# A change to a kernel

A Trainium2 kernel in raw Bass. Each change is traced through the code before it is run; then its result is given, and at the end why.

## The inputs

From the reference program:

~~~python
kernel_name = 'mk_gnn_preln_d2_gnn_r8_f8fe67'
~~~

The reference program's inputs, by name, type and shape:

~~~text
x: float32 [6250, 256]
src: int32 [100000]
dst: int32 [100000]
edge_type_2: int32 [100000]
L0_gnn_mask_embed: float32 [256]
L0_gnn_Wl: float32 [3, 256, 256]
L0_gnn_Wr: float32 [3, 256, 256]
L0_gnn_b: float32 [3, 256]
L0_gnn_gamma: float32 [3, 256]
L0_gnn_beta: float32 [3, 256]
L0_gnn_rmean: float32 [3, 256]
L0_gnn_rvar: float32 [3, 256]
L1_gnn_W_rel: float32 [2, 256, 256]
L1_gnn_b_rel: float32 [2, 256]
L1_gnn_W_ih: float32 [1024, 256]
L1_gnn_b_ih: float32 [1024]
L1_gnn_b_hh: float32 [1024]
L1_gnn_W1: float32 [128, 256]
L1_gnn_b1: float32 [128]
L1_gnn_W2: float32 [128, 128]
L1_gnn_b2: float32 [128]
L1_gnn_W3: float32 [256, 128]
L1_gnn_b3: float32 [256]
~~~

## The kernel

This version passes the check below. Parts that the changes do not touch are left out, as marked.

~~~python
from contextlib import ExitStack
import concourse.bass as bass
from concourse import mybir
F32 = mybir.dt.float32
I32 = mybir.dt.int32
ALU = mybir.AluOpType
ACT = mybir.ActivationFunctionType
N, E, D = 6250, 100000, 256
P = 128
KD = D // P
TN = 125
TILES = N // TN
EP, EC = 125, E // 125
GROUP = 16
HALF = GROUP // 2
CHUNKS = -(-(E // P + TILES) // GROUP) * GROUP
GROUPS = CHUNKS // GROUP
BLOCKS = -(-CHUNKS // P)
CP = BLOCKS * P
LEAD = GROUPS - TILES
W = D + 1
CROW = CP // 2
PS = 4
LAYERS = 3
EPS = 1e-5
SRC_BITS = 13
DST_SHIFT, REL_SHIFT = SRC_BITS, 2 * SRC_BITS
BIG = float(1 << 20)
XB = 5
assert TN * TILES == N and EP * EC == E and CHUNKS * P >= E + TILES * P and LEAD >= 1
HOOKS = {0: (3, 6), 2: (2, 4, 8, 10, 13), 3: (2, 4, 8, 10, 12)}
def gnn(nc, x, src, dst, rel, mask_embed, Wl, Wr, b, gamma, beta, rmean, rvar,
        WrelT, b_rel, WihT, b_ih, b_hh, W1T, b1, W2T, b2, W3T, b3, out):
    ctx = ExitStack()
    with ctx:
        ctx.enter_context(nc.allow_non_contiguous_dma(reason="bias columns and row ends: a few elements"))
        def sb(name, shape, dt=F32):
            return ctx.enter_context(nc.sbuf_tensor(name, shape, dt))
        def sem(name):
            return ctx.enter_context(nc.semaphore(name))
        rec_dram = nc.dram_tensor("rec_dram", (E + P,), I32, kind="Internal").ap()
        slot_dram = nc.dram_tensor("slot_dram", (CP * P,), I32, kind="Internal").ap()
        H = [nc.dram_tensor(f"h{i}_dram", (N, D), F32, kind="Internal").ap() for i in range(LAYERS)]
        X1 = nc.dram_tensor("x1_dram", (N, D), F32, kind="Internal").ap()
        MSG = nc.dram_tensor("msg_dram", (2 * N, D), F32, kind="Internal").ap()
        ident = sb("ident", [P, P])
        ones = sb("ones", [P, P])
        tri = sb("tri", [P, P])
        node_iota = sb("node_iota", [P, TN])
        slot_iota = sb("slot_iota", [P, P])
        chunk_iota = sb("chunk_iota", [TILES, CP])
        chunk_start = sb("chunk_start", [P, BLOCKS])
        bound = sb("bound", [P, TILES + 1])
        tile_p = sb("tile_p", [TILES, 4])
        eps_col = sb("eps_col", [P, 1])
        wl = sb("wl", [P, LAYERS, KD, D])
        wr = sb("wr", [P, LAYERS, KD, D])
        bn = sb("bn", [P, 2, LAYERS * D])
        bnrow = sb("bnrow", [1, 3, LAYERS * D])
        wrel = sb("wrel", [P, 2, KD, D])
# ... lines 61 to 69 left out
        idx0 = sb("idx0", [P, CP], I32)
        idx1 = sb("idx1", [P, CP], I32)
        dloc = sb("dloc", [P, CP])
        keep = sb("keep", [P, CP])
        toff = sb("toff", [1, CP], I32)
        flags = sb("flags", [1, 2], I32)
        acc = sb("acc", [P, TILES * W])
        rows = sb("rows", [P, GROUP, W])
        onehot = sb("onehot", [P, GROUP, TN])
        idx_st = sb("idx_st", [P, GROUP], I32)
        deg = sb("deg", [P, 2])
        aggn = sb("aggn", [P, D])
        ht = sb("ht", [P, D])
        xt = sb("xt", [P, D])
        tT = sb("tT", [P, 4, TN])
        hn = sb("hn", [P, D])
        x1t = sb("x1t", [P, D])
        stat = sb("stat", [P, 12])
        y1 = sb("y1", [P, 4, TN])
        msg = sb("msg", [P, 2, D])
        gate = sb("gate", [P, 6, TN])
        cell = sb("cell", [P, 2, 2, TN])
# ... lines 92 to 102 left out
        tl = sb("tl", [TILES, 8])
# ... lines 104 to 118 left out
        belong = acc[0:TILES, 0:CP]
# ... lines 120 to 140 left out
        weights.append((bihc[:, 0, :], b_ih.rearrange("(c p) -> p c", p=P)))
        weights.append((bihc[:, 1, :], b_hh.rearrange("(c p) -> p c", p=P)))
        weights.append((w1[:, :, :], W1T.rearrange("(k p) n -> p k n", p=P)))
        weights.append((w2[:, :], W2T))
        weights.append((w3[:, :], W3T))
        weights.append((b12[:, 0:1], b1.rearrange("(p a) -> p a", a=1)))
        weights.append((b12[:, 1:2], b2.rearrange("(p a) -> p a", a=1)))
        weights.append((b3r[0:1, :], b3.rearrange("(a d) -> a d", a=1)))
        N_WTS = len(weights)
        N_CONST = 16
        def bank(name):
            return ctx.enter_context(nc.psum_tensor(name, [P, 512], F32))
        ps = [bank(f"ps{i}") for i in range(PS)]
        pA, pB, pC, pD = bank("pA"), bank("pB"), bank("pC"), bank("pD")
        s_const = sem("s_const")
        s_wts = sem("s_wts")
        s_edges = sem("s_edges")
# ... lines 158 to 191 left out
        s_hot = sem("s_hot")
        s_sum = sem("s_sum")
        s_acc0 = sem("s_acc0")
        s_acc = sem("s_acc")
        def dense_sems(n):
            names = ("loaded", "xloaded", "deg", "res", "scaled", "tr", "trc", "z", "new", "stored", "stored2",
                     "var", "sd", "rstd", "norm", "trh", "trhc", "y1", "y1c", "y2", "y2c",
                     "gates", "gatec", "cell", "cellt", "hid", "w1", "w1c", "w2", "w2c")
            return {k: sem(f"s_{n}_{k}") for k in names}
        S_IN = dense_sems("in")
        S_LATE = dense_sems("late")
        block = ctx.enter_context(nc.Block())
        BASE = {L: L * TILES for L in range(LAYERS + 1)}
        def sp_dense(sp, L, t, S):
            rw = bass.ds(t * TN, TN)
            n = BASE[L]
            if L < LAYERS:
                sp.dma_start(ht[0:TN, :], H[L][rw, :]).then_inc(S["loaded"], 16)
            else:
                sp.dma_start(xt[0:TN, :], X1[rw, :]).then_inc(S["loaded"], 16)
            if L == LAYERS - 1:
                sp.dma_start(xt[0:TN, :], x[rw, :]).then_inc(S["xloaded"], 16)
            if L < LAYERS - 1:
                sp.wait_ge(S["new"], t + (n + 1))
                sp.dma_start(H[L + 1][rw, :], hn[0:TN, :]).then_inc(S["stored"], 16)
                sp.wait_ge(S["stored"], t * 16 + 16 * (n + 1))
            elif L == LAYERS - 1:
                sp.wait_ge(S["new"], t + (n + 1))
                sp.dma_start(X1[rw, :], x1t[0:TN, :]).then_inc(S["stored"], 16)
                sp.wait_ge(S["y2c"], t + 1)
                sp.wait_ge(S["stored"], t * 16 + 16 * (n + 1))
                sp.dma_start(MSG.rearrange("(r n) d -> n r d", r=2)[rw, :, :], msg[0:TN, :, :])\
                    .then_inc(S["stored2"], 16)
                sp.wait_ge(S["stored2"], t * 16 + 16)
            else:
                sp.wait_ge(S["new"], t + (n + 1))
                sp.dma_start(out[rw, :], hn[0:TN, :]).then_inc(S["stored"], 16)
                sp.wait_ge(S["stored"], t * 16 + 16 * (n + 1))
        def dve_scale(v, L, t, S):
            n = BASE[L]
            a = acc[0:TN, bass.ds(t * W, D)]
            if L < LAYERS:
                v.tensor_scalar(deg[0:TN, 0:1], acc[0:TN, bass.ds(t * W + D, 1)], 1.0, None, ALU.max)\
                    .then_inc(S["deg"], 1)
                v.wait_ge(S["deg"], t * 2 + (2 * n + 1))
                v.reciprocal(deg[0:TN, 1:2], deg[0:TN, 0:1]).then_inc(S["deg"], 1)
                v.wait_ge(S["deg"], t * 2 + (2 * n + 2))
                v.tensor_scalar(aggn[0:TN, :], a, deg[0:TN, 1:2], None, ALU.mult)\
                    .then_inc(S["scaled"], 1)
            else:
                v.tensor_copy(aggn[0:TN, :], a).then_inc(S["scaled"], 1)
        def dve_new(v, L, t, S):
            n = BASE[L]
            v.wait_ge(S["z"], t + (n + 1))
            v.wait_ge(S["loaded"], t * 16 + 16 * (n + 1))
            if L < LAYERS - 1:
                v.scalar_tensor_tensor(hn[0:TN, :], pB[0:TN, 0:D], 0.0, ht[0:TN, :], ALU.max, ALU.add)\
                    .then_inc(S["new"], 1)
            elif L == LAYERS - 1:
                v.tensor_tensor(x1t[0:TN, :], pB[0:TN, 0:D], ht[0:TN, :], ALU.add)\
                    .then_inc(S["res"], 1)
                v.wait_ge(S["res"], t + 1)
                v.wait_ge(S["xloaded"], t * 16 + 16)
                v.tensor_tensor(x1t[0:TN, :], x1t[0:TN, :], xt[0:TN, :], ALU.add)\
                    .then_inc(S["new"], 1)
                v.wait_ge(S["new"], t + (n + 1))
                v.bn_stats(stat[0:TN, 0:6], x1t[0:TN, :]).then_inc(S["var"], 1)
                v.wait_ge(S["var"], t * 2 + 1)
                v.sem_inc(s_held_v, 1)
                v.bn_aggr(stat[0:TN, 6:8], stat[0:TN, 0:6]).then_inc(S["var"], 1)
            else:
                v.tensor_tensor(hn[0:TN, :], pB[0:TN, 0:D], xt[0:TN, :], ALU.add)\
                    .then_inc(S["new"], 1)
        def dve_norm(v, t, S):
            v.wait_ge(S["sd"], t + 1)
            v.reciprocal(stat[0:TN, 9:10], stat[0:TN, 8:9]).then_inc(S["rstd"], 1)
            v.wait_ge(S["rstd"], t + 1)
            v.tensor_scalar(hn[0:TN, :], x1t[0:TN, :], stat[0:TN, 6:7], stat[0:TN, 9:10],
                            ALU.subtract, ALU.mult).then_inc(S["norm"], 1)
        def dve_cell(v, t, S):
            v.wait_ge(S["gatec"], t + 1)
            v.tensor_tensor(cell[:, 0, :, :], gate[:, 0:2, :], gate[:, 2:4, :], ALU.mult)\
                .then_inc(S["cell"], 1)
            v.wait_ge(S["cellt"], t + 1)
            v.tensor_tensor(cell[:, 0, :, :], gate[:, 4:6, :], cell[:, 1, :, :], ALU.mult)\
                .then_inc(S["hid"], 1)
        def act_turned(a, L, t, S):
            a.wait_ge(S["tr"], t + (BASE[L] + 1))
            k = 4 if L < LAYERS else 2
            a.copy(tT[:, 0:k, :], pA[:, 0:k * TN].rearrange("p (k n) -> p k n", k=k)).then_inc(S["trc"], 1)
        def act_sd(a, t, S):
            a.wait_ge(S["var"], t * 2 + 2)
            a.activation(stat[0:TN, 8:9], stat[0:TN, 7:8], ACT.Sqrt, bias=eps_col[0:TN, :])\
                .then_inc(S["sd"], 1)
        def act_turned_h(a, t, S):
            a.wait_ge(S["trh"], t + 1)
            a.activation(tT[:, 0:2, :], pA[:, 0:2 * TN].rearrange("p (k n) -> p k n", k=2), ACT.Relu)\
                .then_inc(S["trhc"], 1)
        def act_y1(a, t, S):
            a.wait_ge(S["y1"], t + 1)
            for q in range(4):
                i = a.activation(y1[:, q, :], pC[:, q * TN:(q + 1) * TN], ACT.Relu,
                                 bias=brelc[:, q // 2, q % 2:q % 2 + 1])
            i.then_inc(S["y1c"], 1)
        def act_y2(a, t, S):
            a.wait_ge(S["y2"], t + 1)
            a.activation(msg[0:TN, :, :], pD[0:TN, :].rearrange("p (r d) -> p r d", r=2), ACT.Relu)\
                .then_inc(S["y2c"], 1)
        def act_gates(a, t, S):
            a.wait_ge(S["gates"], t + 1)
            for q, (c, f) in enumerate(((0, ACT.Sigmoid), (1, ACT.Sigmoid), (4, ACT.Tanh),
                                        (5, ACT.Tanh), (6, ACT.Sigmoid), (7, ACT.Sigmoid))):
                p = pB[:, q * TN:(q + 1) * TN] if q < 4 else pC[:, (q - 4) * TN:(q - 3) * TN]
                i = a.activation(gate[:, q, :], p, f, bias=bihc[:, 0, c:c + 1])
            i.then_inc(S["gatec"], 1)
            a.wait_ge(S["cell"], t + 1)
            a.activation(cell[:, 1, :, :], cell[:, 0, :, :], ACT.Tanh).then_inc(S["cellt"], 1)
        def act_mlp(a, t, S, k):
            a.wait_ge(S[f"w{k}"], t + 1)
            a.activation(z12[:, k - 1, :], pD[:, (k - 1) * P:(k - 1) * P + TN], ACT.Relu,
                         bias=b12[:, k - 1:k]).then_inc(S[f"w{k}c"], 1)
        def pe_turn(pe, L, t, S):
            n = BASE[L]
            pe.wait_ge(S["scaled"], t + (n + 1))
            if L < LAYERS:
                pe.wait_ge(S["loaded"], t * 16 + 16 * (n + 1))
            for k in range(4 if L < LAYERS else 2):
                frm = aggn if k < 2 else ht
                i = pe.transpose(pA[:, k * TN:(k + 1) * TN], frm[0:TN, (k % 2) * P:(k % 2 + 1) * P],
                                 ident[0:TN, 0:TN])
            i.then_inc(S["tr"], 1)
        def pe_z(pe, L, t, S):
            pe.wait_ge(S["trc"], t + (BASE[L] + 1))
            for k in range(4):
                w = (wl if k < 2 else wr)[:, L, k % 2, :]
                pe.matmul(pB[0:TN, 0:D], tT[:, k, :], w, start=(k == 0), stop=False)
            pe.matmul(pB[0:TN, 0:D], ones[0:1, 0:TN], bnrow[0:1, 0, L * D:(L + 1) * D],
                      start=False, stop=True).then_inc(S["z"], 1)
        def pe_turn_h(pe, t, S):
            pe.wait_ge(S["norm"], t + 1)
            for k in range(2):
                i = pe.transpose(pA[:, k * TN:(k + 1) * TN], hn[0:TN, k * P:(k + 1) * P], ident[0:TN, 0:TN])
            i.then_inc(S["trh"], 1)
        def pe_y1(pe, t, S):
            pe.wait_ge(S["trhc"], t + 1)
            for q in range(4):
                r, m = q // 2, q % 2
                for k in range(2):
                    i = pe.matmul(pC[:, q * TN:(q + 1) * TN], wrel[:, r, k, m * P:(m + 1) * P],
                                  tT[:, k, :], start=(k == 0), stop=(k == 1))
            i.then_inc(S["y1"], 1)
        def pe_y2(pe, t, S):
            pe.wait_ge(S["y1c"], t + 1)
            for r in range(2):
                o = pD[0:TN, r * D:(r + 1) * D]
                for k in range(2):
                    pe.matmul(o, y1[:, 2 * r + k, :], wrel[:, r, k, :], start=(k == 0), stop=False)
                i = pe.matmul(o, ones[0:1, 0:TN], brelr[0:1, r, :], start=False, stop=True)
            i.then_inc(S["y2"], 1)
        def pe_gates(pe, t, S):
            pe.wait_ge(S["trc"], t + (BASE[LAYERS] + 1))
            for q, c in enumerate((0, 1, 4, 5, 6, 7)):
                o = pB[:, q * TN:(q + 1) * TN] if q < 4 else pC[:, (q - 4) * TN:(q - 3) * TN]
                for k in range(2):
                    i = pe.matmul(o, wih[:, k, c * P:(c + 1) * P], tT[:, k, :],
                                  start=(k == 0), stop=(k == 1))
            i.then_inc(S["gates"], 1)
        def pe_w1(pe, t, S):
            pe.wait_ge(S["hid"], t + 1)
            for k in range(2):
                i = pe.matmul(pD[:, 0:TN], w1[:, k, :], cell[:, 0, k, :], start=(k == 0), stop=(k == 1))
            i.then_inc(S["w1"], 1)
        def pe_w2(pe, t, S):
            pe.wait_ge(S["w1c"], t + 1)
            pe.matmul(pD[:, P:P + TN], w2[:, :], z12[:, 0, :], start=True, stop=True).then_inc(S["w2"], 1)
        def pe_w3(pe, t, S):
            pe.wait_ge(S["w2c"], t + 1)
            pe.matmul(pB[0:TN, 0:D], z12[:, 1, :], w3[:, :], start=True, stop=False)
            pe.matmul(pB[0:TN, 0:D], ones[0:1, 0:TN], b3r[0:1, :], start=False, stop=True)\
                .then_inc(S["z"], 1)
        def pe_stages(pe, L, t, S):
            if L < LAYERS - 1:
                return [lambda: pe_turn(pe, L, t, S), lambda: pe_z(pe, L, t, S)]
            if L == LAYERS - 1:
                return [lambda: pe_turn(pe, L, t, S), lambda: pe_z(pe, L, t, S),
                        lambda: pe_turn_h(pe, t, S), lambda: pe_y1(pe, t, S), lambda: pe_y2(pe, t, S)]
            return [lambda: pe_turn(pe, L, t, S), lambda: pe_gates(pe, t, S),
                    lambda: pe_w1(pe, t, S), lambda: pe_w2(pe, t, S), lambda: pe_w3(pe, t, S)]
        def hooks(L):
            return HOOKS[0 if L < LAYERS - 1 else L]
        @block.sync
        def _(sp):
            sp.dma_start(e_dst[:, :], dst.rearrange("(p c) -> p c", c=EC)).then_inc(s_edges, 16)
            sp.dma_start(e_next[0:EP - 1, :], dst.rearrange("(p c) -> p c", c=EC)[1:EP, 0:1])\
                .then_inc(s_edges, 16)
            sp.dma_start(e_src[:, :], src.rearrange("(p c) -> p c", c=EC)).then_inc(s_edges, 16)
            sp.dma_start(e_rel[:, :], rel.rearrange("(p c) -> p c", c=EC)).then_inc(s_edges, 16)
            xv = x.rearrange("(q t p) d -> q p t d", p=TN, t=XB)
            hv = H[0].rearrange("(q t p) d -> q p t d", p=TN, t=XB)
            for q in range(TILES // XB):
                if q >= 2:
                    sp.wait_ge(s_h0[q % 2], 16 * (q // 2))
                sp.dma_start(xs[:, q % 2, :, :], xv[q, :, :, :]).then_inc(s_x[q % 2], 16)
                if q >= 1:
                    sp.wait_ge(s_lnh, q)
                    sp.dma_start(hv[q - 1, :, :, :], xs[:, (q - 1) % 2, :, :])\
                        .then_inc(s_h0[(q - 1) % 2], 16)
            q = TILES // XB
            sp.wait_ge(s_lnh, q)
            sp.dma_start(hv[q - 1, :, :, :], xs[:, (q - 1) % 2, :, :]).then_inc(s_h0[(q - 1) % 2], 16)
            for k in range(2):
                sp.wait_ge(s_h0[k], 16 * (q // 2))
            sp.dma_start(H[0][0:1, :], mask_embed.rearrange("(a d) -> a d", a=1)).then_inc(s_mask, 16)
            sp.wait_ge(s_mask, 16)
            sp.wait_ge(s_rec, 1)
            sp.dma_start(rec_dram[0:E].rearrange("(p c) -> p c", c=EC), e_rec[:, :]).then_inc(s_rec_out, 16)
            sp.dma_start(rec_dram[E:E + P].rearrange("(a d) -> a d", a=1), zero_i[0:1, :])\
                .then_inc(s_rec_out, 16)
            sp.wait_ge(s_rec_out, 32)
            sp.wait_ge(s_flags, 1)
            unsorted = sp.value_load(flags[0:1, 0:1], min_val=0, max_val=1)
            late = sp.value_load(flags[0:1, 1:2], min_val=0, max_val=1)
            with sp.If(unsorted > 0):
                sv = slot_dram.rearrange("(j p c) -> j p c", p=P, c=P)
                for j in range(BLOCKS):
                    sp.dma_start(sv[j, :, :], zero_i[:, :]).then_inc(s_fill, 16)
                sp.wait_ge(s_fill, 16 * BLOCKS)
                sp.wait_ge(s_scat_all, 1)
                sp.dma_start(blk[:, :, :], slot_dram.rearrange("(j p c) -> p j c", p=P, c=P))\
                    .then_inc(s_blk, 16)
                sp.wait_ge(s_blk, 16)
            for L in range(LAYERS + 1):
                with sp.Fori(0, TILES) as t:
                    sp_dense(sp, L, t, S_IN)
                    sp.sem_inc(s_held_s, 1)
                with sp.If(late > 0):
                    with sp.Fori(0, TILES) as t:
                        sp_dense(sp, L, t, S_LATE)
                        sp.sem_inc(s_held_s, 1)
        @block.gpsimd
        def _(g):
            g.memset(ones[:, :], 1.0).then_inc(s_const, 1)
            g.memset(ident[:, :], 0.0).then_inc(s_const, 1)
            g.memset(eps_col[:, :], EPS).then_inc(s_const, 1)
            g.memset(zero_i[:, :], 0).then_inc(s_const, 1)
            g.memset(tile_p[:, 3:4], 0.0).then_inc(s_const, 1)
            g.wait_ge(s_const, 5)
            g.affine_select(out=ident[:, :], in_=ident[:, :], compare_op=ALU.not_equal, fill=1.0, base=0,
                            pattern=[[-1, P]], channel_multiplier=1).then_inc(s_const, 1)
            g.affine_select(out=tri[:, :], in_=ones[:, :], compare_op=ALU.is_gt, fill=0.0, base=0,
                            pattern=[[1, P]], channel_multiplier=-1).then_inc(s_const, 1)
            g.affine_select(out=tile_p[:, 3:4], in_=tile_p[:, 3:4], compare_op=ALU.not_equal, fill=BIG,
                            base=-(TILES - 1), pattern=[[0, 1]], channel_multiplier=1).then_inc(s_const, 1)
            def iota(ap, pattern, base, cm):
                g.iota(ap, pattern=pattern, base=base, channel_multiplier=cm,
                       allow_small_or_imprecise_dtypes=True).then_inc(s_const, 1)
            iota(bound[:, :], [[TN, TILES + 1]], 0, 0)
            iota(node_iota[:, :], [[1, TN]], 0, 0)
            iota(slot_iota[:, :], [[1, P]], 0, 0)
            iota(chunk_iota[:, :], [[1, CP]], 0, 0)
            iota(chunk_start[:, :], [[P * P, BLOCKS]], 0, P)
            iota(tile_p[:, 0:1], [[0, 1]], 0, TN)
            iota(tile_p[:, 1:2], [[0, 1]], 0, W)
            iota(tile_p[:, 2:3], [[0, 1]], GROUP * LEAD, GROUP)
            g.memset(rows[:, :, :], 1.0).then_inc(s_sum, GROUP)
            g.wait_ge(s_flags, 1)
            unsorted = g.value_load(flags[0:1, 0:1], min_val=0, max_val=1)
            late = g.value_load(flags[0:1, 1:2], min_val=0, max_val=1)
            with g.If(unsorted > 0):
                g.wait_ge(s_fill, 16 * BLOCKS)
                with g.Fori(0, EC // 8) as c:
                    g.wait_ge(s_stage, c * 2 + 2)
                    g.sem_inc(s_held_g, 1)
                    for k in range(8):
                        g.indirect_dma_start(
                            slot_dram.rearrange("(n a) -> n a", a=1),
                            bass.IndirectOffsetOnAxis(st_pos[:, k:k + 1], 0),
                            st_rec[:, k:k + 1], None).then_inc(s_scat, 16)
                    g.wait_ge(s_scat, c * 128 + 128)
                    g.nop().then_inc(s_posr, 1)
# ... lines 472 to 481 left out
            for L in range(LAYERS + 1):
                if L > 0:
                    g.wait_ge(S_IN["stored"], 16 * BASE[L])
                    if L == LAYERS:
                        g.wait_ge(S_IN["stored2"], 16 * TILES)
                    with g.If(late > 0):
                        g.wait_ge(S_LATE["stored"], 16 * BASE[L])
                        if L == LAYERS:
                            g.wait_ge(S_LATE["stored2"], 16 * TILES)
                table = H[L] if L < LAYERS else MSG
                with g.Fori(0, GROUPS) as i:
                    for u in range(GROUP):
                        if u % HALF == 0:
                            g.wait_ge(s_idx, i * 2 + (L * (2 * GROUPS + 1) + u // HALF + 1))
                            g.sem_inc(s_held_g, 1)
                        g.indirect_dma_start(rows[:, u, 0:D], None, table,
# ... lines 498 to 500 left out
        def _(a):
# ... lines 502 to 505 left out
            a.wait_ge(s_wts, 16 * N_WTS)
            a.wait_ge(s_const, N_CONST)
            a.activation(bn[:, 0, :], bn[:, 0, :], ACT.Sqrt, bias=eps_col[:, :]).then_inc(s_bnsq, 1)
            for q in range(TILES // XB):
# ... lines 510 to 520 left out
            with a.If(unsorted > 0):
                a.wait_ge(s_pos, 1)
                with a.Fori(0, EC // 8) as c:
                    a.wait_ge(s_posr, c + 1)
                    a.copy(st_pos[:, :], pos_i[:, bass.ds(c * 8, 8)]).then_inc(s_stage, 1)
                    a.copy(st_rec[:, :], e_rec[:, bass.ds(c * 8, 8)]).then_inc(s_stage, 1)
            a.wait_ge(s_table, 1)
            for L in range(LAYERS + 1):
                idx = idx0 if L < LAYERS else idx1
                def stage(i, h, L=L, idx=idx):
                    a.wait_ge(s_sum, i * GROUP + (L * CHUNKS + (h + 1) * HALF))
                    a.copy(idx_st[:, h * HALF:(h + 1) * HALF],
                           idx[:, bass.ds(i * GROUP + h * HALF, HALF)]).then_inc(s_idx, 1)
                def early(t, S):
                    act_turned(a, L, t, S)
                    if L == LAYERS - 1:
                        act_sd(a, t, S)
                    if L == LAYERS:
                        act_gates(a, t, S)
                def late_part(t, S):
                    if L == LAYERS - 1:
                        act_turned_h(a, t, S)
                        act_y1(a, t, S)
                        act_y2(a, t, S)
                    if L == LAYERS:
                        act_mlp(a, t, S, 1)
                        act_mlp(a, t, S, 2)
                a.wait_ge(s_sum, L * CHUNKS + GROUP)
                if L > 0:
                    a.wait_ge(s_idx, L * (2 * GROUPS + 1))
                stage(0, 0)
                for i in range(LEAD):
# ... lines 553 to 564 left out
        def _(v):
            dv = 0
            def step(i):
                nonlocal dv
                i.then_inc(s_dv, 1)
                dv += 1
            def own():
                v.wait_ge(s_dv, dv)
            v.wait_ge(s_const, N_CONST)
            step(v.memset(cntb[:, 0:1], 0.0))
            step(v.memset(cntb[:, TILES:TILES + 1], float(EC)))
# ... lines 576 to 608 left out
            own()
            v.tensor_scalar(tl[:, 3:4], tli[:, 0:1], 1.0, None, ALU.max).then_inc(s_chunks, 1)
            v.wait_ge(s_pe, 2)
            step(v.tensor_copy(tl[:, 4:5], pA[0:TILES, 4:5]))
            own()
            step(v.tensor_tensor(tl[:, 5:6], tl[:, 4:5], tl[:, 3:4], ALU.add))
            step(v.scalar_tensor_tensor(vals[:, 1:2], tl[:, 4:5], -float(P), tl[:, 0:1], ALU.mult, ALU.add))
            step(v.tensor_copy(vals[:, 0:1], tile_p[:, 0:1]))
            step(v.tensor_copy(vals[:, 2:3], tl[:, 1:2]))
            step(v.tensor_scalar(first[:, :], chunk_iota[:, :], tl[:, 4:5], None, ALU.is_equal))
            own()
            step(v.tensor_tensor(tl[:, 6:7], tl[:, 5:6], tile_p[:, 2:3], ALU.is_gt))
            step(v.tensor_tensor(tl[:, 7:8], tl[:, 5:6], tile_p[:, 3:4], ALU.add))
            own()
            step(v.tensor_scalar(belong[:, :], chunk_iota[:, :], tl[:, 7:8], None, ALU.is_lt))
            own()
            v.scalar_tensor_tensor(belong[:, :], chunk_iota[:, :], tl[:, 4:5], belong[:, :],
                                   ALU.is_ge, ALU.mult).then_inc(s_chunks, 1)
            v.wait_ge(s_pe, 3)
            step(v.tensor_copy(info[:, :, :], pA[:, 0:3 * BLOCKS].rearrange("p (j c) -> p j c", c=3)))
            step(v.tensor_scalar(flags[0:1, 1:2], pA[0:1, 32:33], 0.0, None, ALU.is_gt))
            step(v.tensor_copy(flagf[0:1, 0:2], pA[0:1, 34:36]))
            own()
            step(v.tensor_tensor(flagf[0:1, 2:3], flagf[0:1, 0:1], flagf[0:1, 1:2], ALU.add))
            step(v.tensor_tensor(info[:, :, 1], info[:, :, 1], chunk_start[:, :], ALU.add))
            own()
            v.tensor_scalar(flags[0:1, 0:1], flagf[0:1, 2:3], 0.0, None, ALU.is_gt).then_inc(s_dv, 1)
            dv += 1
            step(v.tensor_tensor(info[:, :, 2], info[:, :, 2], info[:, :, 1], ALU.subtract))
            step(v.tensor_scalar(run_start[:, :], info[:, :, 1], float(E), None, ALU.min))
            own()
            v.nop().then_inc(s_flags, 1)
            for h in range(2):
                step(v.tensor_copy(toff[0:1, h * CROW:(h + 1) * CROW], (pB, pC)[h][0:1, 0:CROW]))
                step(v.tensor_scalar(keep[:, h * CROW:(h + 1) * CROW], (ps[0], ps[1])[h][:, 0:CROW], -1.0, 1.0,
                                     ALU.mult, ALU.add))
            v.wait_ge(s_bnsq, 1)
            step(v.reciprocal(bn[:, 0, :], bn[:, 0, :]))
            own()
            step(v.tensor_tensor(bn[:, 1, :], bn[:, 1, :], bn[:, 0, :], ALU.mult))
            step(v.tensor_tensor(bnrow[0:1, 0, :], bnrow[0:1, 0, :], bnrow[0:1, 1, :], ALU.subtract))
            own()
            step(v.tensor_tensor(bnrow[0:1, 0, :], bnrow[0:1, 0, :], bn[0:1, 1, :], ALU.mult))
# ... lines 652 to 658 left out
            for q in range(TILES // XB):
# ... lines 660 to 669 left out
                v.scalar_tensor_tensor(lnm[:, q % 2, :, 0:1], lnm[:, q % 2, :, 0:1], -1.0,
                                       lnm[:, q % 2, :, 2:3], ALU.mult, ALU.mult).then_inc(s_lnr, 1)
            v.wait_ge(s_dv, dv)
            unsorted = v.value_load(flags[0:1, 0:1], min_val=0, max_val=1)
            late = v.value_load(flags[0:1, 1:2], min_val=0, max_val=1)
            v.wait_ge(s_lnh, TILES // XB)
            with v.If(unsorted > 0):
# ... lines 677 to 681 left out
                v.wait_ge(s_scan_pe, 1)
                v.tensor_scalar(slot0[:, :], pA[0:EP, 0:TILES], -1.0, None, ALU.add).then_inc(s_scan, 1)
                v.wait_ge(s_scan, 4)
                with v.Fori(0, TILES) as t:
# ... lines 686 to 688 left out
                    v.scalar_tensor_tensor(e_tmp[:, :], e_f[:, :], bound[0:EP, bass.ds(t + 1, 1)],
                                           e_tmp[:, :], ALU.is_lt, ALU.mult).then_inc(s_scan, 1)
                    v.wait_ge(s_scan, t * 5 + 6)
                    v.tensor_tensor_scan(e_scan[:, :], ones[0:EP, 0:1].to_broadcast([EP, EC]), e_tmp[:, :],
                                         slot0[:, bass.ds(t, 1)], ALU.mult, ALU.add).then_inc(s_scan, 1)
                    v.wait_ge(s_scan, t * 5 + 7)
                    v.tensor_tensor(e_scan[:, :], e_scan[:, :], e_tmp[:, :], ALU.mult).then_inc(s_scan, 1)
                    v.wait_ge(s_scan, t * 5 + 8)
                    v.tensor_tensor(pos_f[:, :], pos_f[:, :], e_scan[:, :], ALU.add).then_inc(s_scan, 1)
                    v.wait_ge(s_scan, t * 5 + 9)
                v.tensor_copy(pos_i[:, :], pos_f[:, :]).then_inc(s_pos, 1)
# ... lines 700 to 727 left out
                    dv += 1
            v.wait_ge(s_dv, dv)
            v.nop().then_inc(s_table, 1)
            v.nop().then_inc(s_acc0, PS)
            v.nop().then_inc(s_acc, PS)
            for L in range(LAYERS + 1):
                def chunk_head(i, L=L):
                    _, offs = nc.values_load_multi_w_load_instructions(
                        toff[0:1, bass.ds(i * GROUP, GROUP)], engines=(mybir.EngineType.DVE,),
                        min_val=0, max_val=(TILES - 1) * W,
                        skip_runtime_bounds_check_because="the table is made of offsets of tiles")
                    for h in range(2):
                        v.wait_ge(s_sum, i * GROUP + (L * CHUNKS + (h + 1) * HALF))
                        v.tensor_tensor(
                            onehot[:, h * HALF:(h + 1) * HALF, :],
                            node_iota[:, :].unsqueeze(1).to_broadcast([P, HALF, TN]),
                            dloc[:, bass.ds(i * GROUP + h * HALF, HALF)].unsqueeze(2)
                            .to_broadcast([P, HALF, TN]), ALU.is_equal).then_inc(s_hot, 1)
                    return offs
                def add(i, u, offs, L=L):
                    v.wait_ge(s_sum, i * GROUP + (L * CHUNKS + GROUP + u + 1))
                    for s_part, c0, c1 in ((s_acc0, 0, P), (s_acc, P, W)):
                        v.wait_ge(s_part, i * GROUP + (L * CHUNKS + PS + u))
                        a = acc[0:TN, bass.ds(offs[u] + c0, c1 - c0)]
                        v.scalar_tensor_tensor(a, a, keep[0:TN, bass.ds(i * GROUP + u, 1)],
                                               ps[u % PS][0:TN, c0:c1], ALU.mult, ALU.add)\
                            .then_inc(s_part, 1)
                def stages(t, S, L=L):
                    out_ = [lambda: dve_new(v, L, t, S)]
                    if L == LAYERS - 1:
                        out_.append(lambda: dve_norm(v, t, S))
                    if L == LAYERS:
                        out_.insert(0, lambda: dve_cell(v, t, S))
                    return out_
                at = {0: (8,), 2: (6, 7), 3: (7, 14)}[0 if L < LAYERS - 1 else L]
                with v.Fori(0, LEAD) as i:
                    offs = chunk_head(i)
                    for u in range(GROUP):
                        add(i, u, offs)
                with v.Fori(0, TILES) as t:
                    i = t + LEAD
                    v.wait_ge(s_acc0, i * GROUP + (L * CHUNKS + PS))
                    v.wait_ge(s_acc, i * GROUP + (L * CHUNKS + PS))
                    dve_scale(v, L, t, S_IN)
                    offs = chunk_head(i)
                    todo = stages(t, S_IN)
                    for u in range(GROUP):
                        add(i, u, offs)
                        if u in at:
                            todo[at.index(u)]()
                with v.If(late > 0):
                    v.wait_ge(s_acc0, (L + 1) * CHUNKS + PS)
                    v.wait_ge(s_acc, (L + 1) * CHUNKS + PS)
                    with v.Fori(0, TILES) as t:
                        dve_scale(v, L, t, S_LATE)
                        for s in stages(t, S_LATE):
                            s()
        @block.tensor
        def _(pe):
            pe.wait_ge(s_float, 2)
            pe.matmul(pA[0:TILES, 0:1], cntb[:, 0:TILES], ones[0:EP, 0:1], start=True, stop=True)
            pe.matmul(pA[0:TILES, 1:2], cntb[:, 1:TILES + 1], ones[0:EP, 0:1], start=True, stop=True)\
                .then_inc(s_pe, 1)
            pe.wait_ge(s_chunks, 1)
            pe.matmul(pA[0:TILES, 4:5], tri[0:TILES, 0:TILES], tl[:, 3:4], start=True, stop=True)\
                .then_inc(s_pe, 1)
            pe.wait_ge(s_chunks, 2)
            for j in range(BLOCKS):
                pe.matmul(pA[:, 3 * j:3 * j + 3], belong[:, j * P:(j + 1) * P], vals[:, :],
                          start=True, stop=True)
            pe.matmul(pA[:, 32:33], ones[0:TILES, :], tl[:, 6:7], start=True, stop=True)
            pe.matmul(pA[:, 34:36], ones[0:EP, :], bad[:, 0:2], start=True, stop=True)
            for h in range(2):
                c = slice(h * CROW, (h + 1) * CROW)
                pe.matmul((pB, pC)[h][0:1, 0:CROW], tile_p[:, 1:2], belong[:, c], start=True, stop=True)
                i = pe.matmul(ps[h][:, 0:CROW], ones[0:TILES, :], first[:, c], start=True, stop=True)
            i.then_inc(s_pe, 1)
            pe.wait_ge(s_flags, 1)
            unsorted = pe.value_load(flags[0:1, 0:1], min_val=0, max_val=1)
            late = pe.value_load(flags[0:1, 1:2], min_val=0, max_val=1)
            with pe.If(unsorted > 0):
                pe.wait_ge(s_scan, 3)
                pe.matmul(pA[0:EP, 0:TILES], tri[0:EP, 0:EP], ncnt[:, :], start=True, stop=False)
                pe.matmul(pA[0:EP, 0:TILES], ones[0:TILES, 0:EP], diag[:, :], start=False, stop=True)\
                    .then_inc(s_scan_pe, 1)
            pe.wait_ge(s_wts, 16 * N_WTS)
            pe.wait_ge(s_unp, 1)
            n = 0
            for k in range(3):
                for h in range(2):
                    c0, c1 = 512 * h, min(512 * (h + 1), CP)
                    for c in range(c0, c1, P):
                        i = pe.transpose((ps + [pA, pB])[n][:, c - c0:c - c0 + P], u_f[:, k, c:c + P],
                                         ident[:, :])
                    i.then_inc(s_turn, 1)
                    n += 1
            pe.wait_ge(s_table, 1)
            for L in range(LAYERS + 1):
                def product(i, u, L=L):
                    if u % HALF == 0:
                        pe.wait_ge(s_hot, i * 2 + (L * 2 * GROUPS + u // HALF + 1))
                    pe.wait_ge(s_rows[u], i * 16 + 16 * (L * GROUPS + 1))
                    pe.wait_ge(s_acc, i * GROUP + (L * CHUNKS + u + 1))
                    pe.matmul(ps[u % PS][0:TN, 0:W], onehot[:, u, :], rows[:, u, :], start=True, stop=True)\
                        .then_inc(s_sum, 1)
                with pe.Fori(0, LEAD) as i:
                    for u in range(GROUP):
                        product(i, u)
                with pe.Fori(0, TILES) as t:
                    todo = pe_stages(pe, L, t, S_IN)
                    for u in range(GROUP):
                        product(t + LEAD, u)
                        if u in hooks(L):
                            todo[hooks(L).index(u)]()
                with pe.If(late > 0):
                    with pe.Fori(0, TILES) as t:
                        for s in pe_stages(pe, L, t, S_LATE):
                            s()
_NAMES = ["x", "src", "dst", "edge_type_2", "L0_gnn_mask_embed", "L0_gnn_Wl", "L0_gnn_Wr", "L0_gnn_b",
          "L0_gnn_gamma", "L0_gnn_beta", "L0_gnn_rmean", "L0_gnn_rvar", "L1_gnn_W_rel", "L1_gnn_b_rel",
          "L1_gnn_W_ih", "L1_gnn_b_ih", "L1_gnn_b_hh", "L1_gnn_W1", "L1_gnn_b1", "L1_gnn_W2", "L1_gnn_b2",
          "L1_gnn_W3", "L1_gnn_b3"]
_TURNED = ("L1_gnn_W_rel", "L1_gnn_W_ih", "L1_gnn_W1", "L1_gnn_W2", "L1_gnn_W3")
def kernel(**inputs):
# ... lines 852 to 857 left out
    for name in _NAMES:
# ... lines 859 to 863 left out
        args.append(nc.dram_tensor(f"in_{name}_dram", a.shape, _mybir.dt.from_np(a.dtype),
                                   kind="ExternalInput").ap())
    args.append(nc.dram_tensor("out_0_dram", (N, D), _mybir.dt.float32, kind="ExternalOutput").ap())
# ... lines 867 to 870 left out
~~~

## The check

Each version is built for the chip and then run in the instruction-level simulator with its race detector on. The run must end, and the outputs must be finite and agree with the reference within bounds. A version can fail by a data race, a semaphore race, a deadlock, NaN or inf, wrong values, a read of memory that it has not written, or a refusal by the build. The simulator fills memory that was never written with NaN and refuses most reads of bytes that still belong to an earlier tile.

## Change 1, to the kernel above

~~~diff
--- before.py
+++ after.py
@@ -28,7 +28,9 @@
 BIG = float(1 << 20)
 XB = 5
 assert TN * TILES == N and EP * EC == E and CHUNKS * P >= E + TILES * P and LEAD >= 1
-HOOKS = {0: (3, 6), 2: (2, 4, 8, 10, 13), 3: (2, 4, 8, 10, 12)}
+PE_AT = [(4, 6), (2, 4), (2, 4, 12, 14, 15), (2, 4, 12, 13, 14)]
+DVE_AT = [(0, 1, 2, 8), (0, 7), (0, 1, 7, 8, 9, 10, 11), (0, 9, 10, 15)]
+HOT_AT = (3, 12)
 def gnn(nc, x, src, dst, rel, mask_embed, Wl, Wr, b, gamma, beta, rmean, rvar,
         WrelT, b_rel, WihT, b_ih, b_hh, W1T, b1, W2T, b2, W3T, b3, out):
     ctx = ExitStack()
@@ -77,7 +79,8 @@
         rows = sb("rows", [P, GROUP, W])
         onehot = sb("onehot", [P, GROUP, TN])
         idx_st = sb("idx_st", [P, GROUP], I32)
-        deg = sb("deg", [P, 2])
+        deg = sb("deg", [P, 1])
+        rdeg = sb("rdeg", [P, TILES])
         aggn = sb("aggn", [P, D])
         ht = sb("ht", [P, D])
         xt = sb("xt", [P, D])
@@ -227,54 +230,70 @@
                 sp.wait_ge(S["new"], t + (n + 1))
                 sp.dma_start(out[rw, :], hn[0:TN, :]).then_inc(S["stored"], 16)
                 sp.wait_ge(S["stored"], t * 16 + 16 * (n + 1))
-        def dve_scale(v, L, t, S):
+        def dve_stages(v, L, t, S):
             n = BASE[L]
             a = acc[0:TN, bass.ds(t * W, D)]
-            if L < LAYERS:
-                v.tensor_scalar(deg[0:TN, 0:1], acc[0:TN, bass.ds(t * W + D, 1)], 1.0, None, ALU.max)\
+            inv = rdeg[0:TN, bass.ds(t, 1)]
+            def degree():
+                v.tensor_scalar(deg[0:TN, :], acc[0:TN, bass.ds(t * W + D, 1)], 1.0, None, ALU.max)\
                     .then_inc(S["deg"], 1)
-                v.wait_ge(S["deg"], t * 2 + (2 * n + 1))
-                v.reciprocal(deg[0:TN, 1:2], deg[0:TN, 0:1]).then_inc(S["deg"], 1)
-                v.wait_ge(S["deg"], t * 2 + (2 * n + 2))
-                v.tensor_scalar(aggn[0:TN, :], a, deg[0:TN, 1:2], None, ALU.mult)\
-                    .then_inc(S["scaled"], 1)
-            else:
-                v.tensor_copy(aggn[0:TN, :], a).then_inc(S["scaled"], 1)
-        def dve_new(v, L, t, S):
-            n = BASE[L]
-            v.wait_ge(S["z"], t + (n + 1))
-            v.wait_ge(S["loaded"], t * 16 + 16 * (n + 1))
-            if L < LAYERS - 1:
-                v.scalar_tensor_tensor(hn[0:TN, :], pB[0:TN, 0:D], 0.0, ht[0:TN, :], ALU.max, ALU.add)\
-                    .then_inc(S["new"], 1)
-            elif L == LAYERS - 1:
-                v.tensor_tensor(x1t[0:TN, :], pB[0:TN, 0:D], ht[0:TN, :], ALU.add)\
-                    .then_inc(S["res"], 1)
-                v.wait_ge(S["res"], t + 1)
+            def inverse():
+                v.wait_ge(S["deg"], t * 2 + 1)
+                v.reciprocal(inv, deg[0:TN, :]).then_inc(S["deg"], 1)
+            def scale():
+                if L == 0:
+                    v.wait_ge(S["deg"], t * 2 + 2)
+                if L < LAYERS:
+                    v.tensor_scalar(aggn[0:TN, :], a, inv, None, ALU.mult).then_inc(S["scaled"], 1)
+                else:
+                    v.tensor_copy(aggn[0:TN, :], a).then_inc(S["scaled"], 1)
+            def old():
+                v.wait_ge(S["loaded"], t * 16 + 16 * (n + 1))
                 v.wait_ge(S["xloaded"], t * 16 + 16)
-                v.tensor_tensor(x1t[0:TN, :], x1t[0:TN, :], xt[0:TN, :], ALU.add)\
-                    .then_inc(S["new"], 1)
+                v.tensor_tensor(xt[0:TN, :], ht[0:TN, :], xt[0:TN, :], ALU.add).then_inc(S["res"], 1)
+            def new():
+                v.wait_ge(S["z"], t + (n + 1))
+                if L < LAYERS - 1:
+                    v.wait_ge(S["loaded"], t * 16 + 16 * (n + 1))
+                    v.scalar_tensor_tensor(hn[0:TN, :], pB[0:TN, 0:D], 0.0, ht[0:TN, :], ALU.max, ALU.add)\
+                        .then_inc(S["new"], 1)
+                elif L == LAYERS - 1:
+                    v.wait_ge(S["res"], t + 1)
+                    v.tensor_tensor(x1t[0:TN, :], pB[0:TN, 0:D], xt[0:TN, :], ALU.add)\
+                        .then_inc(S["new"], 1)
+                else:
+                    v.wait_ge(S["loaded"], t * 16 + 16 * (n + 1))
+                    v.tensor_tensor(hn[0:TN, :], pB[0:TN, 0:D], xt[0:TN, :], ALU.add)\
+                        .then_inc(S["new"], 1)
+            def stats():
                 v.wait_ge(S["new"], t + (n + 1))
                 v.bn_stats(stat[0:TN, 0:6], x1t[0:TN, :]).then_inc(S["var"], 1)
+            def variance():
                 v.wait_ge(S["var"], t * 2 + 1)
                 v.sem_inc(s_held_v, 1)
                 v.bn_aggr(stat[0:TN, 6:8], stat[0:TN, 0:6]).then_inc(S["var"], 1)
-            else:
-                v.tensor_tensor(hn[0:TN, :], pB[0:TN, 0:D], xt[0:TN, :], ALU.add)\
-                    .then_inc(S["new"], 1)
-        def dve_norm(v, t, S):
-            v.wait_ge(S["sd"], t + 1)
-            v.reciprocal(stat[0:TN, 9:10], stat[0:TN, 8:9]).then_inc(S["rstd"], 1)
-            v.wait_ge(S["rstd"], t + 1)
-            v.tensor_scalar(hn[0:TN, :], x1t[0:TN, :], stat[0:TN, 6:7], stat[0:TN, 9:10],
-                            ALU.subtract, ALU.mult).then_inc(S["norm"], 1)
-        def dve_cell(v, t, S):
-            v.wait_ge(S["gatec"], t + 1)
-            v.tensor_tensor(cell[:, 0, :, :], gate[:, 0:2, :], gate[:, 2:4, :], ALU.mult)\
-                .then_inc(S["cell"], 1)
-            v.wait_ge(S["cellt"], t + 1)
-            v.tensor_tensor(cell[:, 0, :, :], gate[:, 4:6, :], cell[:, 1, :, :], ALU.mult)\
-                .then_inc(S["hid"], 1)
+            def rstd():
+                v.wait_ge(S["sd"], t + 1)
+                v.reciprocal(stat[0:TN, 9:10], stat[0:TN, 8:9]).then_inc(S["rstd"], 1)
+            def norm():
+                v.wait_ge(S["rstd"], t + 1)
+                v.tensor_scalar(hn[0:TN, :], x1t[0:TN, :], stat[0:TN, 6:7], stat[0:TN, 9:10],
+                                ALU.subtract, ALU.mult).then_inc(S["norm"], 1)
+            def cells():
+                v.wait_ge(S["gatec"], t + 1)
+                v.tensor_tensor(cell[:, 0, :, :], gate[:, 0:2, :], gate[:, 2:4, :], ALU.mult)\
+                    .then_inc(S["cell"], 1)
+            def hidden():
+                v.wait_ge(S["cellt"], t + 1)
+                v.tensor_tensor(cell[:, 0, :, :], gate[:, 4:6, :], cell[:, 1, :, :], ALU.mult)\
+                    .then_inc(S["hid"], 1)
+            if L == 0:
+                return [degree, inverse, scale, new]
+            if L < LAYERS - 1:
+                return [scale, new]
+            if L == LAYERS - 1:
+                return [scale, old, new, stats, variance, rstd, norm]
+            return [scale, cells, hidden, new]
         def act_turned(a, L, t, S):
             a.wait_ge(S["tr"], t + (BASE[L] + 1))
             k = 4 if L < LAYERS else 2
@@ -377,8 +396,6 @@
                         lambda: pe_turn_h(pe, t, S), lambda: pe_y1(pe, t, S), lambda: pe_y2(pe, t, S)]
             return [lambda: pe_turn(pe, L, t, S), lambda: pe_gates(pe, t, S),
                     lambda: pe_w1(pe, t, S), lambda: pe_w2(pe, t, S), lambda: pe_w3(pe, t, S)]
-        def hooks(L):
-            return HOOKS[0 if L < LAYERS - 1 else L]
         @block.sync
         def _(sp):
             sp.dma_start(e_dst[:, :], dst.rearrange("(p c) -> p c", c=EC)).then_inc(s_edges, 16)
@@ -731,19 +748,19 @@
             v.nop().then_inc(s_acc0, PS)
             v.nop().then_inc(s_acc, PS)
             for L in range(LAYERS + 1):
-                def chunk_head(i, L=L):
+                def offsets(i):
                     _, offs = nc.values_load_multi_w_load_instructions(
                         toff[0:1, bass.ds(i * GROUP, GROUP)], engines=(mybir.EngineType.DVE,),
                         min_val=0, max_val=(TILES - 1) * W,
                         skip_runtime_bounds_check_because="the table is made of offsets of tiles")
-                    for h in range(2):
-                        v.wait_ge(s_sum, i * GROUP + (L * CHUNKS + (h + 1) * HALF))
-                        v.tensor_tensor(
-                            onehot[:, h * HALF:(h + 1) * HALF, :],
-                            node_iota[:, :].unsqueeze(1).to_broadcast([P, HALF, TN]),
-                            dloc[:, bass.ds(i * GROUP + h * HALF, HALF)].unsqueeze(2)
-                            .to_broadcast([P, HALF, TN]), ALU.is_equal).then_inc(s_hot, 1)
                     return offs
+                def hot(i, h, L=L):
+                    v.wait_ge(s_sum, i * GROUP + (L * CHUNKS + (h + 1) * HALF))
+                    v.tensor_tensor(
+                        onehot[:, h * HALF:(h + 1) * HALF, :],
+                        node_iota[:, :].unsqueeze(1).to_broadcast([P, HALF, TN]),
+                        dloc[:, bass.ds(i * GROUP + h * HALF, HALF)].unsqueeze(2)
+                        .to_broadcast([P, HALF, TN]), ALU.is_equal).then_inc(s_hot, 1)
                 def add(i, u, offs, L=L):
                     v.wait_ge(s_sum, i * GROUP + (L * CHUNKS + GROUP + u + 1))
                     for s_part, c0, c1 in ((s_acc0, 0, P), (s_acc, P, W)):
@@ -752,35 +769,31 @@
                         v.scalar_tensor_tensor(a, a, keep[0:TN, bass.ds(i * GROUP + u, 1)],
                                                ps[u % PS][0:TN, c0:c1], ALU.mult, ALU.add)\
                             .then_inc(s_part, 1)
-                def stages(t, S, L=L):
-                    out_ = [lambda: dve_new(v, L, t, S)]
-                    if L == LAYERS - 1:
-                        out_.append(lambda: dve_norm(v, t, S))
-                    if L == LAYERS:
-                        out_.insert(0, lambda: dve_cell(v, t, S))
-                    return out_
-                at = {0: (8,), 2: (6, 7), 3: (7, 14)}[0 if L < LAYERS - 1 else L]
-                with v.Fori(0, LEAD) as i:
-                    offs = chunk_head(i)
+                def group(i, todo, L=L):
+                    offs = offsets(i)
                     for u in range(GROUP):
                         add(i, u, offs)
+                        if u == HOT_AT[0]:
+                            hot(i, 1)
+                        if u == HOT_AT[1]:
+                            hot(i + 1, 0)
+                        if todo and u in DVE_AT[L]:
+                            todo[DVE_AT[L].index(u)]()
+                if L > 0:
+                    v.wait_ge(s_hot, L * (2 * GROUPS + 1))
+                v.wait_ge(s_sum, L * CHUNKS + GROUP)
+                hot(0, 0)
+                for i in range(LEAD):
+                    group(i, None)
                 with v.Fori(0, TILES) as t:
-                    i = t + LEAD
-                    v.wait_ge(s_acc0, i * GROUP + (L * CHUNKS + PS))
-                    v.wait_ge(s_acc, i * GROUP + (L * CHUNKS + PS))
-                    dve_scale(v, L, t, S_IN)
-                    offs = chunk_head(i)
-                    todo = stages(t, S_IN)
-                    for u in range(GROUP):
-                        add(i, u, offs)
-                        if u in at:
-                            todo[at.index(u)]()
+                    v.wait_ge(s_acc0, t * GROUP + (LEAD * GROUP + L * CHUNKS + PS))
+                    v.wait_ge(s_acc, t * GROUP + (LEAD * GROUP + L * CHUNKS + PS))
+                    group(t + LEAD, dve_stages(v, L, t, S_IN))
                 with v.If(late > 0):
                     v.wait_ge(s_acc0, (L + 1) * CHUNKS + PS)
                     v.wait_ge(s_acc, (L + 1) * CHUNKS + PS)
                     with v.Fori(0, TILES) as t:
-                        dve_scale(v, L, t, S_LATE)
-                        for s in stages(t, S_LATE):
+                        for s in dve_stages(v, L, t, S_LATE):
                             s()
         @block.tensor
         def _(pe):
@@ -825,7 +838,7 @@
             for L in range(LAYERS + 1):
                 def product(i, u, L=L):
                     if u % HALF == 0:
-                        pe.wait_ge(s_hot, i * 2 + (L * 2 * GROUPS + u // HALF + 1))
+                        pe.wait_ge(s_hot, i * 2 + (L * (2 * GROUPS + 1) + u // HALF + 1))
                     pe.wait_ge(s_rows[u], i * 16 + 16 * (L * GROUPS + 1))
                     pe.wait_ge(s_acc, i * GROUP + (L * CHUNKS + u + 1))
                     pe.matmul(ps[u % PS][0:TN, 0:W], onehot[:, u, :], rows[:, u, :], start=True, stop=True)\
@@ -837,8 +850,8 @@
                     todo = pe_stages(pe, L, t, S_IN)
                     for u in range(GROUP):
                         product(t + LEAD, u)
-                        if u in hooks(L):
-                            todo[hooks(L).index(u)]()
+                        if u in PE_AT[L]:
+                            todo[PE_AT[L].index(u)]()
                 with pe.If(late > 0):
                     with pe.Fori(0, TILES) as t:
                         for s in pe_stages(pe, L, t, S_LATE):
~~~

### Trace

1. The hunks, in order.
 - Constants: `HOOKS` goes; `PE_AT`, `DVE_AT` and `HOT_AT = (3, 12)` arrive.
 - SBUF: `deg` shrinks to [P,1]; `rdeg` [P,50] is new.
 - DVE helpers: `dve_scale`, `dve_new`, `dve_norm` and `dve_cell` become `dve_stages`. It touches `acc`, `deg`, `rdeg`, `aggn`, `ht`, `xt`, `x1t`, `hn`, `stat`, `gate`, `cell`, bank pB and semaphores deg, scaled, res, new, var, rstd, norm, cell and hid.
 - `hooks` is removed.
 - `chunk_head` splits into `offsets` and `hot`; `group` places them and the stages. It touches `onehot`, `dloc`, `toff`, `s_hot`, `s_sum`, `s_acc0`, `s_acc`.
 - PE: the `s_hot` target and hook positions change.

2. Constants. E//P = 781, so CHUNKS = ceil(831/16)*16 = 832, GROUPS = 52, LEAD = 2, BLOCKS = 7, CP = 896, W = 257. `DVE_AT` lengths 4, 2, 7, 4 match the lists returned for L = 0..3. `PE_AT` lengths 2, 2, 5, 5 match `pe_stages`. SBUF growth is about 200 bytes a partition; no sum is needed. Operands of the new ops are fp32 in SBUF with one PSUM input at most, all starting at partition 0, so no two-quadrant hazard arises.

3. `s_hot` count. Per layer: `hot(0, 0)` once, then `hot(i, 1)` and `hot(i + 1, 0)` for 52 groups, which is 105 = 2*GROUPS+1. L = 0: hot(0,0) gives 1, hot(0,1) gives 2, hot(1,0) gives 3. Product(1,0) waits 1*2+0+1 = 3. Product(51,8) waits 102+2 = 104, which is hot(51,1). The 105th is hot(52,0). It reads `dloc` columns 832..839, inside 896. At L = 1, `v.wait_ge(s_hot, 105)` precedes the next write of half 0, and product(0,0) waits 106. The counts agree.

4. Does `hot` overwrite a one-hot in use? hot(i,1) waits `s_sum` i*16+L*832+16. With the seed of 16, that means all products before group i are done. hot(i+1,0) waits i*16+L*832+24, so products 0..7 of group i are done. Both halves are free. The layer start waits L*832+16, all earlier products. This closes.

5. Can hot block PE? hot(i,1) sits after add(3), which needs product 3 only. Product 8 waits for it and is not needed before it. hot(i+1,0) after add(12) needs products 0..7, already consumed. For i = 51 it needs 832+8 at L = 0, i.e. product 823, done before add(12). No cycle.

6. Stages against PE hooks, L = 0. DVE degree, inverse and scale follow add(0), add(1), add(2). PE `pe_turn` follows product 4 and waits `scaled`; `pe_z` follows product 6; `new` follows add(8). Product 8 comes after both PE hooks and its one-hot was issued after add(3). No cycle for t = 0, 25 or 49 as far as printed lines show.

7. Stages at L = 2 and 3. `norm` follows add(11) and `pe_turn_h` follows product 12; `hidden` follows add(10) and `pe_w1` product 12; `new` at L = 3 follows add(15) and `pe_w3` product 14. These agree. But `variance` now follows add(8) and `cells` add(9), both needing gathered rows of the second half. The ACT order of `stage(i, 1)` against `early` is in left-out lines, so a wait cycle there can be neither shown nor excluded.

8. `rdeg` lifetime. L = 0: `degree` increments deg to 2t+1, `inverse` waits that, writes column t and increments to 2t+2, and `scale` waits 2t+2. For t = 0 these are 1, 2, 2; for t = 49 they are 99, 100, 100. Degree of t+1 overwrites `deg` only after scale's wait. Later layers read columns whose writes were already waited for on DVE. The late pass rewrites them under its own semaphores. It closes.

9. `old` at L = 2 writes `xt` after `loaded` and `xloaded`; `new` waits `res`. SP reloads `xt` for t+1 only after `new` and the stores. It closes.

10. `acc` reads. Passing order: wait both part semaphores, `dve_scale`, then the adds. New order: wait both, then `group`, where `add(i, 0)` is issued before `todo[0]`. Question: can group t+LEAD write tile t? The late test is `tl5 > tile_p2` with tile_p2 = 32+16t. When it is false, the real chunks of tile t end at or before chunk 16(t+2), so real chunks do not reach it.

11. The padding chunks need the same test. `tile_p[:, 3:4]` is filled with BIG at partition TILES-1 = 49, so `belong` for tile 49 is true for every chunk at or after its start. `toff` is `tile_p[:, 1:2]` times `belong`, giving 49*257 = 12593 for them. Group 51 covers chunks 816..831. Whether real chunks of tile 49 or padding, all chunks past tile 49's start carry 12593. If tile 49 started later than 816, an earlier tile would be late. At the latest, chunk 831 is tile 49's.
 With roughly even destinations there are about 806 real chunks, so chunk 816 is tile 49's.

12. Trip t = 49, L = 0, i = 51. Before the group, DVE waits `s_acc0` and `s_acc` at 784+32+0+4 = 820. `add(51, 0)` then writes acc[12593:12721] (s_acc0 to 821) and acc[12721:12850] (s_acc to 821). Immediately after, `degree` reads `acc[0:TN, bass.ds(t * W + D, 1)]`, column 12593+256 = 12849, which the second write covers. Does a wait for 821 lie between? `degree` has no wait. The first wait for 821 is in `add(51, 1)`, after it.

13. Does queue order suffice? The Trainium skill's Vector engine page says the DRAIN does not make a same-engine read-after-write safe and reports stale reads without a semaphore. The held rule gives no cover: the add's inputs and output and `degree`'s operands all start in quadrant 0. So the read is unordered against the write.

14. Does the same recur? At t = 49, L = 0, `scale` after add(2) reads columns 12593..12848 while add(2) may be in flight; its deg wait covers DVE work only through `inverse`, issued after add(1). At L = 1, 2, 3, `scale` follows add(0) directly and reads both parts just written. Values are not at stake: padding adds zero with keep 1, so stale and new contents agree. The fault is the missing order, not the number.

15. Weighing. Counts, one-hot reuse, `rdeg` and the L = 0 schedule close. The ACT placement for L = 2 and 3 stays unseen, and would be met later than layer 0 in any case. The read of tile 49 behind padding add(51,0) is reached at the end of layer 0, given the usual chunk count. The forecast is a data race on `acc` in SBUF between `add` and `degree`, both on DVE.

Verdict before the run: it fails with a data race (chance of passing: 14 in 100).

### Result

The version failed with a data race.

~~~text
RaceCondition: Single-core race (core 0)
READ(acc) without proper synchronization with prior op WRITE(acc) which is DVE instruction #2176, but this READ is only synchronized with DVE instructions through #2174.
Prior Instruction I-2306 : DVE TensorScalarPtr out=[dt.float32@acc_set:R[DVE_tmp_2304][[12850, 125], [1, 129]]] in=[dt.float32@acc_set:R[DVE_tmp_2304][[12850, 125], [1, 129]], dt.float32@keep_set:R[DVE_tmp_2297][[896, 125], [1, 1]], dt.float32@ps0_set+128:[[512, 125], [1, 129]]] op0=AluOpType.mult reverse0=False op1=AluOpType.add reverse1=False apply_transpose=False is_tensor_scalar_addr=False is_scalar_tensor_tensor=True is_tensor_tensor_scan=False negate_second_output=False  update:S[s_acc]++1
Current Instruction I-2307 : DVE TensorScalarPtr out=[dt.float32@deg_set:[[1, 125], [1, 1]]] in=[dt.float32@acc_set:R[DVE_tmp_2314][[12850, 125], [1, 1]], 1] op0=AluOpType.max reverse0=False op1=AluOpType.bypass reverse1=False apply_transpose=False is_tensor_scalar_addr=False is_scalar_tensor_tensor=False is_tensor_tensor_scan=False negate_second_output=False  update:S[s_in_deg]++1
~~~

## Trying a fix

Step 12 found it: I-2306, DVE write #2176, is `add`'s second part, 129 columns from `ps0`, counted on `s_acc`; I-2307 is `degree`, synchronized only through #2174. A stage needs its preceding add's counts, which also covers `scale` in step 14.

~~~diff
--- before.py
+++ after.py
@@ -779,4 +779,6 @@
                             hot(i + 1, 0)
                         if todo and u in DVE_AT[L]:
+                            for s_part in (s_acc0, s_acc):
+                                v.wait_ge(s_part, i * GROUP + (L * CHUNKS + PS + u + 1))
                             todo[DVE_AT[L].index(u)]()
                 if L > 0:
~~~

After add(51, 0) at layer 0 both targets are 821, exactly the counts after its two writes, so `degree` is ordered; `scale` gets 823 after add(2), and one past the seeded group base in later layers. DVE waits only for increments already issued, so no new cycle arises. The late pass already waits for full counts. The remaining risk is the left-out ACT order, against `variance` and `cells` in the second half. Chance of passing: 77 in 100.

The patched version failed with a data race.

~~~text
RaceCondition: Single-core race (core 0)
WRITE(acc) without proper synchronization with prior op READ(acc) which is DVE instruction #2177, but this WRITE is only synchronized with DVE instructions through #2176.
Prior Instruction I-2311 : DVE TensorScalarPtr out=[dt.float32@deg_set:[[1, 125], [1, 1]]] in=[dt.float32@acc_set:R[DVE_tmp_2318][[12850, 125], [1, 1]], 1] op0=AluOpType.max reverse0=False op1=AluOpType.bypass reverse1=False apply_transpose=False is_tensor_scalar_addr=False is_scalar_tensor_tensor=False is_tensor_tensor_scan=False negate_second_output=False  update:S[s_in_deg]++1
[cut]
~~~

### A second try, on top of the first

The first fault is gone: `degree` passes its read, and the next hazard shows. The first patch fell short by ordering reads after adds only. The prior READ #2177 is I-2311, `degree`; the unordered WRITE is synchronized through #2176 only. The current instruction is cut; by the code it is likely the `s_acc` part of `add(51, 1)`, which rewrites columns 12721..12849 while `degree` reads 12849. The add waits for `s_sum`, `s_acc0` and `s_acc`, none counting that read. The change set this off by putting acc-reading stages between adds. `scale` has the same slip against `add(51, 3)` at L = 0 and `add(51, 1)` later. Each read needs its own count waited for before the next add: `deg` at 2t+1, moved from `inverse` to `degree`, and `scaled` at t+n+1.

~~~diff
--- before.py
+++ after.py
@@ -238,6 +238,6 @@
                 v.tensor_scalar(deg[0:TN, :], acc[0:TN, bass.ds(t * W + D, 1)], 1.0, None, ALU.max)\
                     .then_inc(S["deg"], 1)
+                v.wait_ge(S["deg"], t * 2 + 1)
             def inverse():
-                v.wait_ge(S["deg"], t * 2 + 1)
                 v.reciprocal(inv, deg[0:TN, :]).then_inc(S["deg"], 1)
             def scale():
@@ -248,4 +248,5 @@
                 else:
                     v.tensor_copy(aggn[0:TN, :], a).then_inc(S["scaled"], 1)
+                v.wait_ge(S["scaled"], t + (n + 1))
             def old():
                 v.wait_ge(S["loaded"], t * 16 + 16 * (n + 1))
~~~

At t = 49, L = 0, `degree` waits for 99 and `scale` for 50, so both reads of acc end before the next add is issued. The targets match the increments in every layer and in the late pass, and DVE waits only on issued work, so these waits cannot deadlock. What remains is L = 2 and 3, where `variance` after add(8) and `cells` after add(9) depend on the left-out ACT order. Chance of passing: 77 in 100.

The patched version passed the check.

The run confirms that the patched lines satisfy the check; the patched version was not run on a chip. They cure the fault but add more order than needed: the waits in `group` precede every stage, even those that never read `acc`, and could sit in `degree` and `scale` alone. `degree` and `scale` now wait for their own reads on every trip, though the order is needed only where the group's adds address the tile being read. Neither the moved wait on `deg` nor the added wait on `scaled` was tested alone. The last forecast errs in "`variance` after add(8)": `DVE_AT[2]` puts `stats` there and `variance` after add(9).

## Why change 1 failed

The rule for the first fault is on the Trainium skill's Vector engine page: the DRAIN does not make a same-engine read-after-write safe. Before the change `dve_scale` stood after the `s_acc0`/`s_acc` waits and before any add of its group, so it never read behind one.

The second fault is the reverse order. The check also refuses a write to bytes that an earlier read on the same Vector queue may still be using, until a completion that covers that read has been waited for or an explicit drain stands between. The passing kernel had such a path without a wait on `scaled` in `add`: the one-hot writes came after `dve_scale` on the DVE queue, PE waited for them through `s_hot` before `product`, and `add` waited for the product through `s_sum`. The change breaks that path in two ways: the reads now stand behind `add(i, 0)`, and `hot(i, 0)` is issued a group earlier. So the product that the next add waits for depends on no one-hot write issued after the read.

Chip harm is unclear: no semaphore orders these accesses there either, but `keep` is 1 for padding, and if its product is zero, which rests on left-out lines, stale and new values agree.

The trace in hindsight. Steps 10 to 13 decided the first fault. For `acc`, the trace asked only whether a read follows a write; it did not ask what orders the next add after that read, which the second message showed. Step 7 is false in "`variance` now follows add(8)": with `DVE_AT[2]` = (0, 1, 7, 8, 9, 10, 11), `stats` follows add(8) and `variance` add(9). Step 7's open doubt about ACT order is settled for the checked run, since the patched version keeps these placements and passed. Step 14's further reads by `scale` are covered by the same waits. Its claim that padding adds zero rests on left-out lines, and step 11's "about 806" is an estimate; neither is shown by the messages.

To carry over. When reads of an accumulator move behind the first add of a group, work out which tile every chunk of that group addresses, padding chunks included, and look for a semaphore path both from the last add that wrote those bytes to the read and from the read to the next add that writes them, even on the same Vector queue.
